# A change to a kernel

A Trainium2 kernel in raw Bass. Each change is traced through the code before it is run; then its result is given, and at the end why.

## The inputs

The reference program's inputs, by name, type and shape:

~~~text
x: float32 [4, 256, 128]
ctx_1024: float32 [4, 512, 128]
g_xattn: float32 [1]
g_ffn: float32 [1]
L0_xattn_Wq: float32 [1024, 128]
L0_xattn_bq: float32 [1024]
L0_xattn_Wk: float32 [1024, 128]
L0_xattn_bk: float32 [1024]
L0_xattn_Wv: float32 [1024, 128]
L0_xattn_bv: float32 [1024]
L0_xattn_Wo: float32 [128, 1024]
L0_xattn_bo: float32 [128]
L0_ffn_router_w: float32 [8, 128]
L0_ffn_w_gate: float32 [8, 128, 256]
L0_ffn_w_up: float32 [8, 128, 256]
L0_ffn_w_down: float32 [8, 256, 128]
L0_ffn_sw_gate: float32 [128, 256]
L0_ffn_sw_up: float32 [128, 256]
L0_ffn_sw_down: float32 [256, 128]
L0_ffn_gate_w: float32 [1, 128]
~~~

## The kernel

This version passes the check below. Parts that the changes do not touch are left out, as marked.

~~~python
from contextlib import ExitStack
import concourse.bass as bass
from concourse import mybir
P = 128
ALU = mybir.AluOpType
ACT = mybir.ActivationFunctionType
AX = mybir.AxisListType
F32 = mybir.dt.float32
F16 = mybir.dt.float16
BF16 = mybir.dt.bfloat16
ACT_SCALE = 4.0
W_SCALE = 16.0
PROJ_SCALE = ACT_SCALE * W_SCALE
ROW_SCALE = 2048.0
EPS = 1e-5
NEVER = 4.0
def flamingo_block(nc, xs, ctxT, small, wqkv, woT, bo, wffn, out):
    T, E = xs.shape
    HP = wqkv.shape[1]
    NB = 4
    L = T // NB
    S = ctxT.shape[1] // NB
    D = 64
    NT = T // P
    KT = S // P
    QT = L // P
    NE = wffn.shape[0]
    NR = NE - 1
    FT = 2
    UN = 2 * NB
    EXP_SCALE = 1.0 / (8.0 * PROJ_SCALE * PROJ_SCALE)
    HALF = T // 2
    assert E == P and L == 256 and S == 512 and T == 1024 and HP == 8 and NE == 9
    with ExitStack() as ctx:
        def sb(name, shape, dt):
            return ctx.enter_context(nc.sbuf_tensor(name, shape, dt))
        def sem(name):
            return ctx.enter_context(nc.semaphore(name))
# ... lines 39 to 41 left out
        xT_hi = sb("xT_hi", [P, T], F16)
        xT_lo = sb("xT_lo", [P, T], F16)
# ... lines 44 to 51 left out
        cols = sb("cols", [P, 2 + 3 * HP + NE], F32)
# ... lines 53 to 71 left out
        prob_sum = sb("prob_sum", [P, 4, L], F32)
# ... lines 73 to 90 left out
        sum_hi = sb("sum_hi", [P, 4, L], F16)
        sum_lo = sb("sum_lo", [P, 4, L], F16)
# ... lines 93 to 111 left out
        silu = probs[:, 0, :].rearrange("p (a b) -> p a b", a=2)
        hid = probs[:, 1, :].rearrange("p (a b) -> p a b", a=2)
        hid_hi = k_both[:, 0, :, :].rearrange("p a (f t) -> p a f t", f=FT)
        hid_lo = k_both[:, 1, :, :].rearrange("p a (f t) -> p a f t", f=FT)
        wf_hi = k_hi[:, 0:1536].rearrange("p (a b) -> p a b", a=2)
        wf_lo = k_lo[:, 0:1536].rearrange("p (a b) -> p a b", a=2)
        banks = [ctx.enter_context(nc.psum_tensor(f"bank{i}", [P, 512], F32)) for i in range(8)]
        near = [banks[0], banks[1]]
        score = [banks[2], banks[3]]
        outs = [banks[4], banks[5]]
# ... lines 122 to 133 left out
        GROUP = {(1, 0): 0, (1, 1): 1, (2, 0): 2, (2, 1): 3, (3, 0): 4, (3, 1): 5, (4, 0): 6, (5, 0): 7,
                 (6, 0): 8, (7, 0): 9}
        FIRST_ORDER = (2, 0, 3, 4, 5, 1, 6, 7, 8, 9)
        def loop_pairs(eng, body):
            body(0, 0, True, False)
            with eng.Fori(0, (HP - 2) // 2) as i:
                body(2 * i + 1, 1, False, False)
                body(2 * i + 2, 0, False, False)
            body(HP - 1, 1, False, True)
        def loop_experts(eng, body):
            body(0, 0, True, False)
            body(1, 1, False, False)
            with eng.Fori(0, (NE - 3) // 2) as i:
                body(2 * i + 2, 0, False, False)
                body(2 * i + 3, 1, False, False)
            body(NE - 1, 0, False, True)
        @block.sync
        def _(sp):
            xv = xs.rearrange("(t p) e -> p t e", p=P)
            def load_x(h):
                sp.dma_start(x_in[:, 4 * h:4 * h + 4, :], xv[:, 4 * h:4 * h + 4, :]).then_inc(s[f"x{h}_loaded"], 16)
            def load_ctx(n):
                sp.dma_start(ctx32[:, n * S:(n + 1) * S], ctxT[:, n * S:(n + 1) * S]).then_inc(s[f"ctx{n}_loaded"], 16)
# ... lines 157 to 168 left out
            for h in range(2):
                rows = slice(D * h, D * h + D)
                for half in (slice(0, D), slice(D, P)):
                    sp.dma_start(k_both[half, 0, h, 0:S], (k_hi if half.start == 0 else k_lo)[rows, 0:S]).then_inc(s[f"start_near{h}"], 16)
                    sp.dma_start(q_twice[half, 0, h, 0:HALF], q_hi[rows, 0:HALF]).then_inc(s[f"start_near{h}"], 16)
                sp.dma_start(k_row[0:D, 0, h, 0:S], k_hi[rows, 0:S]).then_inc(s[f"start_row{h}"], 16)
# ... lines 175 to 208 left out
            def load_expert(e, par):
                sp.wait_ge(s["wf_done"], 2 * e - 2)
                sp.dma_start(wf[:, par:par + 1, :], wffn[bass.ds(e, 1)].rearrange("e p f -> p e f")).then_inc(s[f"wf{par}_loaded"], 16)
# ... lines 212 to 216 left out
            for h in range(2):
                sp.wait_ge(s["summed"], 2 * NE - 1 + h)
                sp.dma_start(ov[:, 4 * h:4 * h + 4, :], x_mid[:, 4 * h:4 * h + 4, :]).then_inc(s["stored"], 16)
            sp.wait_ge(s["stored"], 32)
        @block.gpsimd
        def _(pool):
# ... lines 223 to 242 left out
            last.then_inc(s["consts"], 1)
            def low_sums(m, n):
                pool.wait_ge(s["sum_hi_done"], m + 1)
                slots = slice(n % 2 * 2, n % 2 * 2 + 2)
                pool.tensor_tensor(sum_lo[:, slots, :], prob_sum[:, slots, :], sum_hi[:, slots, :],
                                  ALU.subtract).then_inc(s["sum_lo_done"], 1)
            def low_o(m, hp, n):
                pool.wait_ge(s["oT_hi_done"], m + 1)
                pool.tensor_tensor(oT_lo[:, bass.ds(hp, 1), n * L:(n + 1) * L], o_norm[:, n % 2:n % 2 + 1, :],
                                   oT_hi[:, bass.ds(hp, 1), n * L:(n + 1) * L], ALU.subtract).then_inc(s["oT_done"], 1)
            def body(hp, par, first, last):
                for u in range(UN):
                    U, n, slot = hp * UN + u, u // 2, (u // 2) % 2 * 2 + u % 2
                    if u % 2 == 1 and (not first or n >= 1):
                        low_sums(4 * hp + n - 1, (n - 1) % 2)
                    if not first or u >= 1:
                        pool.wait_ge(s["sums_done"], U)
                    pool.wait_ge(s["probs_done"], 2 * U + 2)
                    pool.tensor_tensor(part_sum[:, :], probs[:, slot, 0:2 * L], probs[:, slot, 2 * L:4 * L],
                                       ALU.add).then_inc(s["sums_half"], 1)
                    pool.wait_ge(s["sums_half"], U + 1)
                    if u % 2 == 0 and (not first or n >= 2):
                        pool.wait_ge(s["sum_lo_done"], 4 * hp + n - 1)
                    pool.tensor_tensor(prob_sum[:, slot, :], part_sum[:, 0:L], part_sum[:, L:2 * L],
                                       ALU.add).then_inc(s["sums_done"], 1)
                    if u % 2 == 1:
                        if n >= 2:
                            low_o(4 * hp + n - 2, hp, n - 2)
                        elif not first:
                            low_o(4 * hp + n - 2, hp - 1, n + 2)
            loop_pairs(pool, body)
            low_sums(4 * HP - 1, 1)
            low_o(4 * HP - 2, HP - 1, 2)
            low_o(4 * HP - 1, HP - 1, 3)
            def expert(e, par, first, last):
                for c in range(4):
                    C, tc, ft = 4 * e + c, c // 2, c % 2
                    pool.wait_ge(s["hid_hi_done"], C + 1)
                    pool.tensor_tensor(hid_lo[:, par, ft, tc * 512:(tc + 1) * 512], hid[:, c % 2, :],
                                       hid_hi[:, par, ft, tc * 512:(tc + 1) * 512], ALU.subtract).then_inc(s["hid_lo_done"], 1)
            loop_experts(pool, expert)
        @block.scalar
        def _(act):
            act.dma_start(cols[:, :], small).then_inc(s["cols_loaded"], 16)
            act.wait_ge(s["cols_loaded"], 16)
            act.activation(tanh_g[:, :], g_col, ACT.Tanh).then_inc(s["tanh_done"], 1)
            act.preload_act_table_set("natural_log_exp_and_others")
            def split_w(hp, par):
                act.activation(w_hi[:, par:par + 1, :], w_qkv[:, bass.ds(hp, 1), :], ACT.Copy,
                               scale=W_SCALE).then_inc(s["w_hi_done"], 1)
            def rstd_guess(half, at):
                act.wait_ge(s["stats_done"], at + 1)
                act.activation(ln_var[:, 4 * half:4 * half + 4], mean_var[:, 4 * half:4 * half + 4, 1], ACT.Ln,
                               bias=eps_col[:, 0:1]).then_inc(s["ln_half"], 1)
                act.wait_ge(s["ln_half"], at + 1)
                act.activation(rstd0[:, 4 * half:4 * half + 4], ln_var[:, 4 * half:4 * half + 4], ACT.Exp,
                               scale=-0.5).then_inc(s["var_ready"], 1)
            def high_x(half, at):
                act.wait_ge(s["transposed"], at + 1)
                act.activation(xT_hi[:, half * HALF:(half + 1) * HALF], (outs if at < 2 else misc)[half][:, :],
                               ACT.Copy).then_inc(s["xT_hi_done"], 1)
            def high_ctx(n):
                act.wait_ge(s[f"ctx{n}_loaded"], 16)
                act.activation(ctx_hi[:, n * S:(n + 1) * S], ctx32[:, n * S:(n + 1) * S], ACT.Copy,
                               scale=ACT_SCALE).then_inc(s["ctx_hi_done"], 1)
            def evacuate(hp1, par1, j, g, first):
                act.wait_ge(s["projected"], 10 * hp1 + j + 1)
# ... lines 310 to 326 left out
            def place_shift(U, u, par, qt):
                act.wait_ge(s["shift_made"], 2 * U + qt + 1)
                at = u // 2 * L + qt * P
                act.activation(q_row[D:D + 1, par, u % 2, at:at + P], near[qt][D:D + 1, 0:P],
                               ACT.Copy).then_inc(s["shift_done"], 1)
            def reciprocal_guess(m, n, first=False):
                if not first:
                    act.wait_ge(s["psum_read"], m)
                act.wait_ge(s["pv_done"], m + 1)
                act.activation(ln_den[:, :], outs[n % 2][:, L:2 * L], ACT.Ln).then_inc(s["ln_done"], 1)
                act.wait_ge(s["ln_done"], m + 1)
                act.activation(rec_den[:, :], ln_den[:, :], ACT.Exp, scale=-1.0).then_inc(s["rec_done"], 1)
            def high_o(m, hp, n):
                act.wait_ge(s["div_done"], m + 1)
                act.activation(oT_hi[:, bass.ds(hp, 1), n * L:(n + 1) * L], o_norm[:, n % 2:n % 2 + 1, :],
                               ACT.Copy).then_inc(s["oT_hi_done"], 1)
# ... lines 343 to 359 left out
            evacuate(0, 0, 9, 9, True)
            def split_gate_up(e, par):
                act.wait_ge(s[f"wf{par}_loaded"], 8 * (e - par) + 16)
                act.activation(wf_hi[:, par, 0:512], wf[:, par, 0:512], ACT.Copy, scale=W_SCALE).then_inc(s["wf_hi_done"], 1)
            def split_down(par):
                act.activation(wf_hi[:, par, 512:768], wf[:, par, 512:768], ACT.Copy, scale=W_SCALE).then_inc(s["wf_hi_done"], 1)
            def high_sums(m, n):
                act.wait_ge(s["sums_done"], 2 * m + 2)
                slots = slice(n % 2 * 2, n % 2 * 2 + 2)
                act.activation(sum_hi[:, slots, :], prob_sum[:, slots, :], ACT.Copy).then_inc(s["sum_hi_done"], 1)
            def body(hp, par, first, last):
                for u in range(UN):
                    U, n, h = hp * UN + u, u // 2, u % 2
                    slot = n % 2 * 2 + h
                    if u == UN - 1 and first:
                        act.wait_ge(s["consts"], 7)
                    if u == 0 and not last:
                        if first:
                            act.wait_ge(s["w_rest_loaded"], 16)
                        split_w(hp + 1, 1 - par)
                    if first and u == 2:
                        act.wait_ge(s["wo_loaded"], 16)
                        act.activation(wo_hi[:, :, :], wo[:, :, :], ACT.Copy, scale=W_SCALE).then_inc(s["wo_hi_done"], 1)
                        act.activation(router_hi[:, :], router, ACT.Copy, scale=W_SCALE).then_inc(s["router_hi_done"], 1)
                    if last and u == 2:
                        act.wait_ge(s["k0_moved"], 32 * HP)
                        act.wait_ge(s["k1_moved"], 32 * HP)
                        act.wait_ge(s["row_moved"], 32 * HP)
                        split_gate_up(0, 0)
                        split_down(0)
                    for half in range(2):
                        if u < UN - 1:
                            place_shift(U + 1, u + 1, par, half)
                        elif not last:
                            place_shift(U + 1, 0, 1 - par, half)
                        act.wait_ge(s["scores_done"], 2 * U + half + 1)
                        if half == 0 and (not first or n >= 2):
                            act.wait_ge(s["values_done"], 4 * hp + n - 1)
                        act.activation(probs[:, slot, half * 512:(half + 1) * 512], score[half][:, :], ACT.Exp,
                                       scale=EXP_SCALE).then_inc(s["probs_done"], 1)
                        if not last and (u, half) in GROUP:
                            evacuate(hp + 1, 1 - par, GROUP[u, half], GROUP[u, half], False)
                        if (h, half) == (1, 0) and (not first or n >= 1):
                            high_sums(4 * hp + n - 1, (n - 1) % 2)
                        if not first or n >= 2:
                            if (h, half) == (0, 1):
                                reciprocal_guess(4 * hp + n - 2, n % 2, first and n == 2)
                        if (h, half) == (0, 0):
                            if n >= 3:
                                high_o(4 * hp + n - 3, hp, n - 3)
                            elif not first:
                                high_o(4 * hp + n - 3, hp - 1, n + 1)
            loop_pairs(act, body)
            reciprocal_guess(4 * HP - 2, 0)
            high_sums(4 * HP - 1, 1)
            high_o(4 * HP - 3, HP - 1, 1)
            high_o(4 * HP - 2, HP - 1, 2)
            reciprocal_guess(4 * HP - 1, 1)
            high_o(4 * HP - 1, HP - 1, 3)
            rstd_guess(0, 2)
            high_x(0, 2)
            rstd_guess(1, 3)
            act.preload_act_table_set("silu_and_others")
            def high_hidden(C, par, c):
                act.wait_ge(s["hid_done"], C + 1)
                act.activation(hid_hi[:, par, c % 2, (c // 2) * 512:(c // 2 + 1) * 512], hid[:, c % 2, :],
                               ACT.Copy).then_inc(s["hid_hi_done"], 1)
            def expert(e, par, first, last):
                for c in range(4):
                    C = 4 * e + c
                    act.wait_ge(s["gu_done"], C + 1)
                    if not first or c >= 2:
                        act.wait_ge(s["hid_done"], C - 1)
                    act.activation(silu[:, c % 2, :], score[c % 2][:, :], ACT.Silu, scale=1.0 / PROJ_SCALE).then_inc(s["silu_done"], 1)
                    if c == 0:
                        if not first:
                            high_hidden(C - 1, 1 - par, 3)
                        else:
                            high_x(1, 3)
                    else:
                        if c == 1 and not first:
                            act.wait_ge(s["down_done"], 2 * e - 2)
                        high_hidden(C - 1, par, c - 1)
                    if c == 1 and first:
                        act.wait_ge(s["route_exp"], 1)
                        act.activation(r_b[:, :, :], r_a[:, :, :], ACT.Exp).then_inc(s["route_act"], 1)
                        act.activation(gate_e[:, :], logits[:, :, NR], ACT.Exp, scale=-1.0).then_inc(s["route_act"], 1)
                        act.preload_act_table_set("silu_and_others")
                    if c == 1 and not last:
                        split_gate_up(e + 1, 1 - par)
                    if c == 3 and not last:
                        if not first:
                            act.wait_ge(s["down_done"], 2 * e)
                        split_down(1 - par)
            loop_experts(act, expert)
            high_hidden(4 * NE - 1, 0, 3)
        @block.vector
        def _(dve):
            dve.memset(eps_col[:, :], EPS)
            def layer_stats(src, tiles, at):
                for t in tiles:
                    dve.bn_stats(stats[:, t, :], src[:, t, :]).then_inc(s["stats_half"], 1)
# ... lines 462 to 465 left out
            def layer_norm(src, half, at):
                hs = slice(4 * half, 4 * half + 4)
                step = 3 * at
                dve.wait_ge(s["var_ready"], at + 1)
                dve.wait_ge(s["stats_done"], at + 1)
                dve.scalar_tensor_tensor(newton[:, hs], mean_var[:, hs, 1], EPS, rstd0[:, hs], ALU.add,
                                         ALU.mult).then_inc(s["rstd_done"], 1)
                dve.wait_ge(s["rstd_done"], step + 1)
                dve.scalar_tensor_tensor(newton2[:, hs], newton[:, hs], -0.5 * ACT_SCALE, rstd0[:, hs], ALU.mult,
                                         ALU.mult).then_inc(s["rstd_done"], 1)
                dve.wait_ge(s["rstd_done"], step + 2)
                dve.scalar_tensor_tensor(rstd[:, hs], newton2[:, hs], 1.5 * ACT_SCALE, rstd0[:, hs], ALU.add,
                                         ALU.mult).then_inc(s["rstd_done"], 1)
                dve.wait_ge(s["rstd_done"], step + 3)
                for t in range(4 * half, 4 * half + 4):
                    dve.tensor_scalar(x_norm[:, t, :], src[:, t, :], mean_var[:, t, 0:1], rstd[:, t:t + 1],
                                      ALU.subtract, ALU.mult).then_inc(s["normed"], 1)
            def low_x(half, at):
                dve.wait_ge(s["xT_hi_done"], at + 1)
                dve.tensor_tensor(xT_lo[:, half * HALF:(half + 1) * HALF], (outs if at < 2 else misc)[half][:, :],
                                  xT_hi[:, half * HALF:(half + 1) * HALF], ALU.subtract).then_inc(s["xT_done"], 1)
            def low_w(hp, par):
                dve.tensor_scalar(bias_pair[:, par:par + 1, :], bias_qk[:, bass.ds(hp, 1), :], PROJ_SCALE, None,
                                  ALU.mult).then_inc(s["bias_done"], 1)
                dve.wait_ge(s["w_hi_done"], hp + 1)
                dve.scalar_tensor_tensor(w_lo[:, par:par + 1, :], w_qkv[:, bass.ds(hp, 1), :], W_SCALE,
                                         w_hi[:, par:par + 1, :], ALU.mult, ALU.subtract).then_inc(s["w_done"], 1)
            def low_ctx(n):
                dve.wait_ge(s["ctx_hi_done"], n + 1)
                dve.scalar_tensor_tensor(ctx_lo[:, n * S:(n + 1) * S], ctx32[:, n * S:(n + 1) * S], ACT_SCALE,
                                         ctx_hi[:, n * S:(n + 1) * S], ALU.mult, ALU.subtract).then_inc(s["ctx_done"], 1)
            def low_part(hp1, par1, j, g):
                dve.wait_ge(s["hi_done"], 6 * hp1 + j + 1)
# ... lines 499 to 504 left out
                dve.scalar_tensor_tensor(lo[:, at:at + 512], misc[j % 2][:, :], b, hi[:, at:at + 512],
                                         ALU.add, ALU.subtract).then_inc(s["lo_done"], 1)
            def take_max(U, u, qt, first):
                dve.wait_ge(s["near_done"], 2 * U + qt + 1)
                if not first:
                    dve.wait_ge(s["shift_made"], 2 * U + qt - 3)
                dve.tensor_reduce(max_cols[:, u % 2, qt, D:D + 1], near[qt][:, :], AX.X, ALU.max).then_inc(s["max_done"], 1)
            def divide(m, n, first=False):
                if not first:
                    dve.wait_ge(s["div_done"], m)
                dve.wait_ge(s["rec_done"], m + 1)
                dve.tensor_tensor(den_rec[:, :], outs[n % 2][:, L:2 * L], rec_den[:, :], ALU.mult).then_inc(s["div_half"], 1)
                dve.tensor_tensor(o_rec[:, :], outs[n % 2][:, 0:L], rec_den[:, :], ALU.mult).then_inc(s["psum_read"], 1)
                dve.wait_ge(s["div_half"], m + 1)
                dve.wait_ge(s["psum_read"], m + 1)
                dve.scalar_tensor_tensor(o_norm[:, n % 2, :], den_rec[:, :], -2.0, o_rec[:, :], ALU.add,
                                         ALU.mult).then_inc(s["div_done"], 1)
            def low_gate_up(e, par):
                dve.wait_ge(s["wf_hi_done"], 2 * e + 1)
                dve.scalar_tensor_tensor(wf_lo[:, par, 0:512], wf[:, par, 0:512], W_SCALE, wf_hi[:, par, 0:512],
                                         ALU.mult, ALU.subtract).then_inc(s["wf_done"], 1)
            def low_down(e, par):
                dve.wait_ge(s["wf_hi_done"], 2 * e + 2)
                dve.scalar_tensor_tensor(wf_lo[:, par, 512:768], wf[:, par, 512:768], W_SCALE, wf_hi[:, par, 512:768],
                                         ALU.mult, ALU.subtract).then_inc(s["wf_done"], 1)
            dve.wait_ge(s["x0_loaded"], 16)
            layer_stats(x_in, range(0, 4), 0).then_inc(s["stats_done"], 1)
# ... lines 532 to 549 left out
            dve.scalar_tensor_tensor(bvw, wo[:, :, :], W_SCALE, bias_v.unsqueeze(2).broadcast_to([P, HP, P]),
                                     ALU.mult, ALU.mult).then_inc(s["bias_prod"], 1)
            dve.tensor_scalar(bo_row[:, :], bo_row[:, :], W_SCALE, None, ALU.mult).then_inc(s["bias_prod"], 1)
            dve.wait_ge(s["consts"], 4)
            for i in range(4):
                take_max(i // 2, i // 2, i % 2, True)
            dve.wait_ge(s["bias_sum"], 1)
            dve.tensor_scalar(bias_out[:, :], outs[0][:, 0:P], 1.0 / W_SCALE, None, ALU.mult).then_inc(s["bias_out_done"], 1)
            def body(hp, par, first, last):
                for u in range(UN):
                    U, n, h = hp * UN + u, u // 2, u % 2
                    if u == 0 and not last:
                        low_w(hp + 1, 1 - par)
                    if first and u == 1:
                        dve.wait_ge(s["tanh_done"], 1)
                        dve.wait_ge(s["bias_out_done"], 1)
                        dve.tensor_scalar(attn_gate[:, :], tanh_g[:, 0:1], -1.0 / (PROJ_SCALE * W_SCALE), None,
                                          ALU.mult).then_inc(s["gate_ready"], 1)
                        dve.scalar_tensor_tensor(x_mid[:, :, :], bias_out[:, :].unsqueeze(1).broadcast_to([P, NT, P]),
                                                 tanh_g[:, 0:1], x_in[:, :, :], ALU.mult, ALU.add).then_inc(s["mid_start"], 1)
                    if first and u == 4:
                        dve.wait_ge(s["wo_hi_done"], 1)
                        dve.scalar_tensor_tensor(wo_lo[:, :, :], wo[:, :, :], W_SCALE, wo_hi[:, :, :], ALU.mult,
                                                 ALU.subtract).then_inc(s["wo_done"], 1)
                        dve.wait_ge(s["router_hi_done"], 1)
                        dve.scalar_tensor_tensor(router_lo[:, :], router, W_SCALE, router_hi[:, :], ALU.mult,
                                                 ALU.subtract).then_inc(s["router_done"], 1)
                    if last and u == 4:
                        low_gate_up(0, 0)
                        low_down(0, 0)
                    for half in range(2):
                        if not (last and u >= UN - 2):
                            take_max(U + 2, u, half, False)
                        if not last and GROUP.get((u, half), 9) < 6:
                            low_part(hp + 1, 1 - par, GROUP[u, half], GROUP[u, half])
                        if (h, half) == (1, 0) and (not first or n >= 2):
                            if not first:
                                dve.wait_ge(s["oT_done"], 4 * hp + n - 3)
                            divide(4 * hp + n - 2, n % 2, first and n == 2)
            loop_pairs(dve, body)
            dve.wait_ge(s["oT_done"], 4 * HP - 3)
            divide(4 * HP - 2, 0)
            dve.wait_ge(s["oT_done"], 4 * HP - 2)
            divide(4 * HP - 1, 1)
            dve.wait_ge(s["gate_ready"], 1)
            dve.wait_ge(s["mid_start"], 1)
            def add_attention(quarter):
                qs = slice(2 * quarter, 2 * quarter + 2)
                dve.wait_ge(s["y_done"], quarter + 1)
                dve.scalar_tensor_tensor(x_mid[:, qs, :], banks[quarter][:, 0:2 * P].rearrange("p (a b) -> p a b", a=2), attn_gate[:, 0:1], x_mid[:, qs, :],
                                         ALU.mult, ALU.add).then_inc(s["attn_done"], 1)
                dve.wait_ge(s["attn_done"], quarter + 1)
                return layer_stats(x_mid, range(2 * quarter, 2 * quarter + 2), 8 + 2 * quarter)
            add_attention(0)
            add_attention(1).then_inc(s["stats_done"], 1)
            layer_norm(x_mid, 0, 2)
            add_attention(2)
            add_attention(3).then_inc(s["stats_done"], 1)
            low_x(0, 2)
            layer_norm(x_mid, 1, 3)
            count = [0]
            def link(ins):
                count[0] += 1
                ins.then_inc(s["route"], 1)
                dve.wait_ge(s["route"], count[0])
            def over_experts(col):
                return col[:, :].unsqueeze(2).broadcast_to([P, NT, NR])
            order = order_e[:, :].unsqueeze(1).broadcast_to([P, NT, NR])
            def route_logits():
                dve.wait_ge(s["logits_done"], 1)
                link(dve.tensor_scalar(logits[:, :, :], banks[0][:, 0:16 * NT].rearrange("p (t e) -> p t e", e=16)[:, :, 0:NE],
                                       1.0 / PROJ_SCALE, None, ALU.mult))
                link(dve.tensor_reduce(r_m[:, :], logits[:, :, 0:NR], AX.X, ALU.max))
                dve.tensor_tensor(r_a[:, :, :], logits[:, :, 0:NR], over_experts(r_m), ALU.subtract).then_inc(s["route_exp"], 1)
            def route_softmax():
                dve.wait_ge(s["route_act"], 2)
                link(dve.tensor_reduce(r_s[:, :], r_b[:, :, :], AX.X, ALU.add))
                link(dve.reciprocal(r_m[:, :], r_s[:, :]))
                link(dve.tensor_tensor(prob_e[:, :, :], r_b[:, :, :], over_experts(r_m), ALU.mult))
            def pick(dst, src):
                link(dve.tensor_reduce(r_m[:, :], src[:, :, :], AX.X, ALU.max))
                link(dve.tensor_tensor(r_a[:, :, :], src[:, :, :], over_experts(r_m), ALU.is_ge))
                link(dve.tensor_tensor(r_b[:, :, :], r_a[:, :, :], order, ALU.mult))
                link(dve.tensor_reduce(r_s[:, :], r_b[:, :, :], AX.X, ALU.max))
                link(dve.tensor_tensor(dst[:, :, :], r_b[:, :, :], over_experts(r_s), ALU.is_equal))
            def route_first():
                dve.wait_ge(s["consts"], 9)
                pick(first_e, prob_e)
                link(dve.scalar_tensor_tensor(r_c[:, :, :], first_e[:, :, :], -NEVER, prob_e[:, :, :], ALU.mult, ALU.add))
            def route_second():
                pick(r_a, r_c)
                link(dve.tensor_tensor(r_b[:, :, :], r_a[:, :, :], first_e[:, :, :], ALU.add))
                link(dve.tensor_tensor(mix[:, :, 0:NR], r_b[:, :, :], prob_e[:, :, :], ALU.mult))
            def route_gate():
                link(dve.tensor_scalar(r_s[:, :], gate_e[:, :], 1.0, None, ALU.add))
                link(dve.reciprocal(mix[:, :, NR], r_s[:, :]))
                dve.tensor_scalar(mix[:, :, :], mix[:, :, :], tanh_g[:, 1:2], 1.0 / (PROJ_SCALE * W_SCALE), ALU.mult,
                                  ALU.mult).then_inc(s["mix_done"], 1)
            def combine(at, e, yb):
                dve.wait_ge(s["down_done"], at + 1)
                for t in range(4):
                    last = dve.scalar_tensor_tensor(x_mid[:, 4 * yb + t, :], misc[yb][:, t * P:(t + 1) * P],
                                                    mix[:, 4 * yb + t, bass.ds(e, 1)], x_mid[:, 4 * yb + t, :],
                                                    ALU.mult, ALU.add)
                last.then_inc(s["summed"], 1)
            def expert(e, par, first, last):
                second = isinstance(e, int) and e == 1
                for c in range(4):
                    C = 4 * e + c
                    dve.wait_ge(s["silu_done"], C + 1)
                    if not first or c >= 2:
                        dve.wait_ge(s["hid_lo_done"], C - 1)
                    dve.tensor_tensor(hid[:, c % 2, :], outs[c % 2][:, :], silu[:, c % 2, :], ALU.mult).then_inc(s["hid_done"], 1)
                    if first and c == 0:
                        low_x(1, 3)
                    if first and c == 1:
                        route_logits()
                    if not first and c >= 2:
                        if second and c == 2:
                            dve.wait_ge(s["mix_done"], 1)
                        combine(2 * e - 2 + c - 2, e - 1, c - 2)
                    if c == 1 and not last:
                        low_gate_up(e + 1, 1 - par)
                    if first and c == 2:
                        route_softmax()
                    if c == 3 and not last:
                        low_down(e + 1, 1 - par)
                    if first and c == 3:
                        route_first()
                    if second and c == 0:
                        route_second()
                    if second and c == 1:
                        route_gate()
            loop_experts(dve, expert)
            combine(2 * NE - 2, NE - 1, 0)
            combine(2 * NE - 1, NE - 1, 1)
        @block.tensor
        def _(pe):
            def three(out_ap, lhs_hi, lhs_lo, rhs_hi, rhs_lo, start=True, stop=True):
                pe.matmul(out_ap, lhs_hi, rhs_hi, start=start, stop=False)
                pe.matmul(out_ap, lhs_hi, rhs_lo, start=False, stop=False)
                return pe.matmul(out_ap, lhs_lo, rhs_hi, start=False, stop=stop)
            def turn_x(half, at):
                for j in range(4):
                    pe.wait_ge(s["normed"], 4 * at + j + 1)
                    last = pe.transpose((outs if at < 2 else misc)[half][:, j * P:(j + 1) * P], x_norm[:, 4 * half + j, :], ident[:, :])
                last.then_inc(s["transposed"], 1)
# ... lines 697 to 720 left out
            def near_scores(u, par, qt):
                n, h = u // 2, u % 2
                cols = slice(n * L + qt * P, n * L + (qt + 1) * P)
                pe.matmul(near[qt][:, :], q_twice[:, par, h, cols], k_both[:, par, h, n * S:(n + 1) * S],
                          start=True, stop=True).then_inc(s["near_done"], 1)
            def turn_max(U, u, qt):
                pe.wait_ge(s["max_done"], 2 * U + qt + 1)
                pe.matmul(near[qt][:, 0:P], max_cols[:, u % 2, qt, :], neg_ident[:, :], start=True,
                          stop=True).then_inc(s["shift_made"], 1)
            def scores(U, u, par, half):
                n, h = u // 2, u % 2
# ... lines 732 to 739 left out
                last.then_inc(s["scores_done"], 1)
            def weigh_values(m, n, vpar, kt, guard):
                bank = outs[n % 2]
                if kt == 0:
                    pe.wait_ge(s["probs_done"], 4 * m + 4)
                    pe.wait_ge(s["v_done"], m + 1)
                    if guard:
                        pe.wait_ge(s["psum_read"], m - 1)
                for h in range(2):
                    last = pe.matmul(bank[D * h:D * h + D, 0:L], v_sb[:, vpar, n * KT + kt, D * h:D * h + D],
                                     probs[:, n % 2 * 2 + h, kt * L:(kt + 1) * L], start=(kt == 0), stop=(kt == 3))
                if kt == 3:
                    last.then_inc(s["values_done"], 1)
            def sum_probs(m, n):
                bank = outs[n % 2]
                pe.wait_ge(s["sum_hi_done"], m + 1)
                for h in range(2):
                    pe.matmul(bank[D * h:D * h + D, L:2 * L], ones16[:, :], sum_hi[:, n % 2 * 2 + h, :],
                              start=True, stop=False)
                pe.wait_ge(s["sum_lo_done"], m + 1)
                for h in range(2):
                    last = pe.matmul(bank[D * h:D * h + D, L:2 * L], ones16[:, :], sum_lo[:, n % 2 * 2 + h, :],
                                     start=False, stop=True)
                last.then_inc(s["pv_done"], 1)
            pe.wait_ge(s["consts"], 1)
            project(0, 0, 0, FIRST_ORDER[0], True)
            turn_x(0, 0)
            pe.wait_ge(s["xT_done"], 1)
            project(0, 0, 1, FIRST_ORDER[1], True)
            turn_x(1, 1)
            for j in range(2, 8):
                if FIRST_ORDER[j] == 1:
                    pe.wait_ge(s["xT_done"], 2)
                project(0, 0, j, FIRST_ORDER[j], True)
            pe.wait_ge(s["consts"], 6)
            pe.wait_ge(s["bias_prod"], 2)
            for hp in range(HP):
                pe.matmul(outs[0][:, 0:P], ones[:, :], bvw[:, hp, :], start=(hp == 0), stop=False)
            pe.matmul(outs[0][:, 0:P], ones[0:1, :], bo_row[:, :], start=False, stop=True).then_inc(s["bias_sum"], 1)
            project(0, 0, 8, FIRST_ORDER[8], True)
            pe.wait_ge(s["start_near0"], 64)
# ... lines 781 to 789 left out
            def body(hp, par, first, last):
                for u in range(UN):
                    U, n, h = hp * UN + u, u // 2, u % 2
                    for half in range(2):
                        if half == 0:
                            pe.wait_ge(s["shift_done"], 2 * U + 2)
                        if not first or u >= 1:
                            pe.wait_ge(s["probs_done"], 2 * U + half - 1)
                        if half == 0 and (u == 0 and not first or first and u == 2):
                            pe.wait_ge(s["row_moved"], 32 * hp + 32)
                        if first and u < 2 and half == 0:
                            pe.wait_ge(s[f"start_row{u}"], 32)
                        scores(U, u, par, half)
                        if not last and (u, half) in GROUP:
                            project(hp + 1, 1 - par, GROUP[u, half], GROUP[u, half], False)
                        if n >= 1:
                            if first and n == 1 and (h, half) == (0, 0):
                                pe.wait_ge(s["bias_out_done"], 1)
                            weigh_values(4 * hp + n - 1, n - 1, par, 2 * h + half, not first or n >= 3)
                        elif not first:
                            weigh_values(4 * hp + n - 1, NB - 1, 1 - par, 2 * h + half, True)
                        if (h, half) == (0, 1) and (not first or n >= 2):
                            sum_probs(4 * hp + n - 2, n % 2)
                        if not (last and u >= UN - 2):
                            pe.wait_ge(s["shift_done"], 2 * U + half + 3)
                            if u == UN - 2 and half == 0:
                                if first:
                                    pe.wait_ge(s["consts"], 8)
                                pe.wait_ge(s["q_moved"], 96 * hp + 192)
                                pe.wait_ge(s["k0_moved"], 32 * hp + 64)
                            if u == UN - 1 and half == 0:
                                pe.wait_ge(s["k1_moved"], 32 * hp + 64)
                            if first and half == 0:
                                if u < 2:
                                    pe.wait_ge(s[f"k{u}_moved"], 32)
                                if u == 2:
                                    pe.wait_ge(s["q_moved"], 96)
                            near_scores((u + 2) % UN, par if u < UN - 2 else 1 - par, half)
                        if half == 0:
                            if not (last and u == UN - 1):
                                turn_max(U + 1, (u + 1) % UN, 1)
                        elif not (last and u >= UN - 2):
                            turn_max(U + 2, (u + 2) % UN, 0)
            loop_pairs(pe, body)
            for kt in range(KT):
                weigh_values(4 * HP - 1, NB - 1, 1, kt, True)
                if kt == 0:
                    sum_probs(4 * HP - 2, 0)
            def project_out(t):
                pe.wait_ge(s["oT_done"], 4 * (HP - 1) + t // QT + 1)
                cols = slice(t * P, (t + 1) * P)
                for hp in range(HP):
                    last = three(banks[t // 2][:, (t % 2) * P:(t % 2 + 1) * P], oT_hi[:, hp, cols], oT_lo[:, hp, cols],
                                 wo_hi[:, hp, :], wo_lo[:, hp, :], start=(hp == 0), stop=(hp == HP - 1))
                if t % 2 == 1:
                    last.then_inc(s["y_done"], 1)
            pe.wait_ge(s["wo_done"], 1)
            project_out(0)
            sum_probs(4 * HP - 1, 1)
            for t in range(1, NT):
                project_out(t)
            turn_x(0, 2)
            def make_logits():
                pe.wait_ge(s["router_done"], 1)
                pe.wait_ge(s["attn_done"], 1)
                for t in range(NT):
                    if t == NT // 2:
                        pe.wait_ge(s["xT_done"], 4)
                    cols = slice(t * P, (t + 1) * P)
                    last = three(near[0][:, 16 * t:16 * t + NE], xT_hi[:, cols], xT_lo[:, cols], router_hi[:, :], router_lo[:, :])
                last.then_inc(s["logits_done"], 1)
            def gate_up(e, C, c, par, first):
                tc, ft = c // 2, c % 2
                if c == 0:
                    pe.wait_ge(s["wf_done"], 2 * e + 1)
                    if first:
                        pe.wait_ge(s["xT_done"], 3)
                if not first or c >= 2:
                    pe.wait_ge(s["hid_done"], C - 1)
                cols = slice(tc * 512, (tc + 1) * 512)
                g = slice(ft * P, (ft + 1) * P)
                u = slice((FT + ft) * P, (FT + ft + 1) * P)
                three(score[c % 2][:, :], wf_hi[:, par, g], wf_lo[:, par, g], xT_hi[:, cols], xT_lo[:, cols])
                three(outs[c % 2][:, :], wf_hi[:, par, u], wf_lo[:, par, u], xT_hi[:, cols],
                      xT_lo[:, cols]).then_inc(s["gu_done"], 1)
            def down(e, par, yb, first):
                if yb == 0:
                    pe.wait_ge(s["wf_done"], 2 * e + 2)
                pe.wait_ge(s["hid_lo_done"], 4 * e + 2 * yb + 2)
                if not first:
                    pe.wait_ge(s["summed"], 2 * e - 1 + yb)
                for t in range(4):
                    cols = slice((4 * yb + t) * P, (4 * yb + t + 1) * P)
                    for ft in range(FT):
                        d = slice((2 * FT + ft) * P, (2 * FT + ft + 1) * P)
                        last = three(misc[yb][:, t * P:(t + 1) * P], hid_hi[:, par, ft, cols], hid_lo[:, par, ft, cols],
                                     wf_hi[:, par, d], wf_lo[:, par, d], start=(ft == 0), stop=(ft == FT - 1))
                last.then_inc(s["down_done"], 1)
            def expert(e, par, first, last):
                second = not first and isinstance(e, int) and e == 1
                for c in range(4):
                    gate_up(e, 4 * e + c, c, par, first)
                    if c == 1 and first:
                        turn_x(1, 3)
                        make_logits()
                    if c in (1, 2) and not first:
                        down(e - 1, 1 - par, c - 1, second)
            loop_experts(pe, expert)
            down(NE - 1, 0, 0, False)
            down(NE - 1, 0, 1, False)
def kernel(x, ctx_1024, g_xattn, g_ffn, L0_xattn_Wq, L0_xattn_bq, L0_xattn_Wk, L0_xattn_bk, L0_xattn_Wv,
           L0_xattn_bv, L0_xattn_Wo, L0_xattn_bo, L0_ffn_router_w, L0_ffn_w_gate, L0_ffn_w_up, L0_ffn_w_down,
           L0_ffn_sw_gate, L0_ffn_sw_up, L0_ffn_sw_down, L0_ffn_gate_w):
    import numpy as np
    import concourse.bacc as bacc
    from concourse import mybir as mb
    from concourse.bass_utils import run_bass_kernel_spmd
    a = np.asarray
    x, c = a(x), a(ctx_1024)
    B, Lq, Em = x.shape
    pairs = L0_xattn_Wq.shape[0] // 128
    gate = np.concatenate([a(L0_ffn_w_gate), a(L0_ffn_sw_gate)[None]])
    up = np.concatenate([a(L0_ffn_w_up), a(L0_ffn_sw_up)[None]])
    down = np.concatenate([a(L0_ffn_w_down), a(L0_ffn_sw_down)[None]])
    n_e, F, _ = down.shape
    down = down.reshape(n_e, F // 128, 128, Em).transpose(0, 2, 1, 3).reshape(n_e, 128, -1)
    wqkv = np.stack([a(w).reshape(pairs, 128, Em).transpose(2, 0, 1) for w in (L0_xattn_Wq, L0_xattn_Wk, L0_xattn_Wv)], axis=2)
    data = {
        "xs": x.reshape(B * Lq, Em),
        "ctxT": c.reshape(-1, Em).T,
        "small": np.concatenate([
            np.broadcast_to(a(g_xattn).reshape(1, 1), (128, 1)), np.broadcast_to(a(g_ffn).reshape(1, 1), (128, 1)),
            np.stack([a(L0_xattn_bq).reshape(pairs, 128).T, a(L0_xattn_bk).reshape(pairs, 128).T], axis=2).reshape(128, -1),
            a(L0_xattn_bv).reshape(pairs, 128).T, np.concatenate([a(L0_ffn_router_w), a(L0_ffn_gate_w)]).T], axis=1),
        "wqkv": wqkv.reshape(Em, pairs, 3 * 128),
        "woT": a(L0_xattn_Wo).T,
        "bo": a(L0_xattn_bo).reshape(1, Em),
        "wffn": np.concatenate([gate, up, down], axis=2),
    }
    nc = bacc.Bacc("TRN2", target_bir_lowering=False, num_devices=1)
    arrays, args = {}, {}
    for name, value in data.items():
        value = np.ascontiguousarray(value)
        arrays[name] = value
        args[name] = nc.dram_tensor(name, value.shape, mb.dt.from_np(value.dtype), kind="ExternalInput").ap()
    y = nc.dram_tensor("y", (B * Lq, Em), mb.dt.float32, kind="ExternalOutput").ap()
    flamingo_block(nc, out=y, **args)
    result = run_bass_kernel_spmd(nc, [arrays], core_ids=[0])
    return result.results[0]["y"].reshape(B, Lq, Em)
~~~

## The check

Each version is built for the chip and then run in the instruction-level simulator with its race detector on. The run must end, and the outputs must be finite and agree with the reference within bounds. A version can fail by a data race, a semaphore race, a deadlock, NaN or inf, wrong values, a read of memory that it has not written, or a refusal by the build. The simulator fills memory that was never written with NaN and refuses most reads of bytes that still belong to an earlier tile. The race detector takes semaphore waits and drains, with what follows from them, as order. Queue order serves between TensorE's matmuls and transposes, except in the row-tile case below; on another engine it does not order a compute instruction's write after an earlier compute instruction's read, whatever the distance. It also counts as data races, when nothing orders them, two engines on one PSUM bank and 32-partition quadrant, reads included; two matmuls from different row tiles of one tiling mode into one bank and quadrant; and two Pool instructions in which different Q7 cores both read or both write the same 16 partitions, the cores being counted from each operand's start partition. A wait on an engine's compute instruction covers its earlier compute instructions. Most reads of SBUF or PSUM bytes last written under another tensor's name are refused, padding included.

## Change 1, to the kernel above

~~~diff
--- before.py
+++ after.py
@@ -140,6 +140,9 @@
                 body(2 * i + 1, 1, False, False)
                 body(2 * i + 2, 0, False, False)
             body(HP - 1, 1, False, True)
+        GU_BANKS = ((banks[2], banks[4]), (banks[3], banks[5]), (banks[0], banks[1]))
+        GU_SLOT = ((0, 1, 2, 1), (0, 2, 1, 2))
+        GU_BACK = (4, 3, 3, 2)
         def loop_experts(eng, body):
             body(0, 0, True, False)
             body(1, 1, False, False)
@@ -271,7 +274,6 @@
                         elif not first:
                             low_o(4 * hp + n - 2, hp - 1, n + 2)
             loop_pairs(pool, body)
-            low_sums(4 * HP - 1, 1)
             low_o(4 * HP - 2, HP - 1, 2)
             low_o(4 * HP - 1, HP - 1, 3)
             def expert(e, par, first, last):
@@ -385,8 +387,9 @@
                         act.wait_ge(s["k0_moved"], 32 * HP)
                         act.wait_ge(s["k1_moved"], 32 * HP)
                         act.wait_ge(s["row_moved"], 32 * HP)
-                        split_gate_up(0, 0)
-                        split_down(0)
+                        for e in range(2):
+                            split_gate_up(e, e)
+                            split_down(e)
                     for half in range(2):
                         if u < UN - 1:
                             place_shift(U + 1, u + 1, par, half)
@@ -410,9 +413,9 @@
                             elif not first:
                                 high_o(4 * hp + n - 3, hp - 1, n + 1)
             loop_pairs(act, body)
+            high_o(4 * HP - 3, HP - 1, 1)
             reciprocal_guess(4 * HP - 2, 0)
             high_sums(4 * HP - 1, 1)
-            high_o(4 * HP - 3, HP - 1, 1)
             high_o(4 * HP - 2, HP - 1, 2)
             reciprocal_guess(4 * HP - 1, 1)
             high_o(4 * HP - 1, HP - 1, 3)
@@ -430,7 +433,7 @@
                     act.wait_ge(s["gu_done"], C + 1)
                     if not first or c >= 2:
                         act.wait_ge(s["hid_done"], C - 1)
-                    act.activation(silu[:, c % 2, :], score[c % 2][:, :], ACT.Silu, scale=1.0 / PROJ_SCALE).then_inc(s["silu_done"], 1)
+                    act.activation(silu[:, c % 2, :], GU_BANKS[GU_SLOT[par][c]][0][:, :], ACT.Silu, scale=1.0 / PROJ_SCALE).then_inc(s["silu_done"], 1)
                     if c == 0:
                         if not first:
                             high_hidden(C - 1, 1 - par, 3)
@@ -445,11 +448,10 @@
                         act.activation(r_b[:, :, :], r_a[:, :, :], ACT.Exp).then_inc(s["route_act"], 1)
                         act.activation(gate_e[:, :], logits[:, :, NR], ACT.Exp, scale=-1.0).then_inc(s["route_act"], 1)
                         act.preload_act_table_set("silu_and_others")
-                    if c == 1 and not last:
+                    if c == 1 and not first and not last:
                         split_gate_up(e + 1, 1 - par)
-                    if c == 3 and not last:
-                        if not first:
-                            act.wait_ge(s["down_done"], 2 * e)
+                    if c == 3 and not first and not last:
+                        act.wait_ge(s["down_done"], 2 * e)
                         split_down(1 - par)
             loop_experts(act, expert)
             high_hidden(4 * NE - 1, 0, 3)
@@ -575,8 +577,9 @@
                         dve.scalar_tensor_tensor(router_lo[:, :], router, W_SCALE, router_hi[:, :], ALU.mult,
                                                  ALU.subtract).then_inc(s["router_done"], 1)
                     if last and u == 4:
-                        low_gate_up(0, 0)
-                        low_down(0, 0)
+                        for e in range(2):
+                            low_gate_up(e, e)
+                            low_down(e, e)
                     for half in range(2):
                         if not (last and u >= UN - 2):
                             take_max(U + 2, u, half, False)
@@ -589,6 +592,9 @@
             loop_pairs(dve, body)
             dve.wait_ge(s["oT_done"], 4 * HP - 3)
             divide(4 * HP - 2, 0)
+            dve.wait_ge(s["sum_hi_done"], 4 * HP)
+            dve.tensor_tensor(sum_lo[:, 2:4, :], prob_sum[:, 2:4, :], sum_hi[:, 2:4, :],
+                              ALU.subtract).then_inc(s["sum_lo_done"], 1)
             dve.wait_ge(s["oT_done"], 4 * HP - 2)
             divide(4 * HP - 1, 1)
             dve.wait_ge(s["gate_ready"], 1)
@@ -604,8 +610,8 @@
             add_attention(1).then_inc(s["stats_done"], 1)
             layer_norm(x_mid, 0, 2)
             add_attention(2)
+            low_x(0, 2)
             add_attention(3).then_inc(s["stats_done"], 1)
-            low_x(0, 2)
             layer_norm(x_mid, 1, 3)
             count = [0]
             def link(ins):
@@ -616,7 +622,7 @@
                 return col[:, :].unsqueeze(2).broadcast_to([P, NT, NR])
             order = order_e[:, :].unsqueeze(1).broadcast_to([P, NT, NR])
             def route_logits():
-                dve.wait_ge(s["logits_done"], 1)
+                dve.wait_ge(s["logits_done"], 2)
                 link(dve.tensor_scalar(logits[:, :, :], banks[0][:, 0:16 * NT].rearrange("p (t e) -> p t e", e=16)[:, :, 0:NE],
                                        1.0 / PROJ_SCALE, None, ALU.mult))
                 link(dve.tensor_reduce(r_m[:, :], logits[:, :, 0:NR], AX.X, ALU.max))
@@ -659,20 +665,21 @@
                     dve.wait_ge(s["silu_done"], C + 1)
                     if not first or c >= 2:
                         dve.wait_ge(s["hid_lo_done"], C - 1)
-                    dve.tensor_tensor(hid[:, c % 2, :], outs[c % 2][:, :], silu[:, c % 2, :], ALU.mult).then_inc(s["hid_done"], 1)
+                    dve.tensor_tensor(hid[:, c % 2, :], GU_BANKS[GU_SLOT[par][c]][1][:, :], silu[:, c % 2, :],
+                                      ALU.mult).then_inc(s["hid_done"], 1)
                     if first and c == 0:
                         low_x(1, 3)
                     if first and c == 1:
                         route_logits()
-                    if not first and c >= 2:
+                    if not first and not last and c >= 2:
                         if second and c == 2:
                             dve.wait_ge(s["mix_done"], 1)
                         combine(2 * e - 2 + c - 2, e - 1, c - 2)
-                    if c == 1 and not last:
+                    if c == 1 and not first and not last:
                         low_gate_up(e + 1, 1 - par)
                     if first and c == 2:
                         route_softmax()
-                    if c == 3 and not last:
+                    if c == 3 and not first and not last:
                         low_down(e + 1, 1 - par)
                     if first and c == 3:
                         route_first()
@@ -681,6 +688,8 @@
                     if second and c == 1:
                         route_gate()
             loop_experts(dve, expert)
+            combine(2 * NE - 4, NE - 2, 0)
+            combine(2 * NE - 3, NE - 2, 1)
             combine(2 * NE - 2, NE - 1, 0)
             combine(2 * NE - 1, NE - 1, 1)
         @block.tensor
@@ -831,10 +840,6 @@
                         elif not (last and u >= UN - 2):
                             turn_max(U + 2, (u + 2) % UN, 0)
             loop_pairs(pe, body)
-            for kt in range(KT):
-                weigh_values(4 * HP - 1, NB - 1, 1, kt, True)
-                if kt == 0:
-                    sum_probs(4 * HP - 2, 0)
             def project_out(t):
                 pe.wait_ge(s["oT_done"], 4 * (HP - 1) + t // QT + 1)
                 cols = slice(t * P, (t + 1) * P)
@@ -845,16 +850,23 @@
                     last.then_inc(s["y_done"], 1)
             pe.wait_ge(s["wo_done"], 1)
             project_out(0)
+            project_out(1)
+            sum_probs(4 * HP - 2, 0)
+            for kt in range(KT):
+                weigh_values(4 * HP - 1, NB - 1, 1, kt, True)
+            project_out(2)
             sum_probs(4 * HP - 1, 1)
-            for t in range(1, NT):
+            for t in range(3, NT - 1):
                 project_out(t)
             turn_x(0, 2)
-            def make_logits():
-                pe.wait_ge(s["router_done"], 1)
-                pe.wait_ge(s["attn_done"], 1)
-                for t in range(NT):
-                    if t == NT // 2:
-                        pe.wait_ge(s["xT_done"], 4)
+            project_out(NT - 1)
+            def make_logits(half):
+                if half == 0:
+                    pe.wait_ge(s["router_done"], 1)
+                    pe.wait_ge(s["attn_done"], 1)
+                else:
+                    pe.wait_ge(s["xT_done"], 4)
+                for t in range(4 * half, 4 * half + 4):
                     cols = slice(t * P, (t + 1) * P)
                     last = three(near[0][:, 16 * t:16 * t + NE], xT_hi[:, cols], xT_lo[:, cols], router_hi[:, :], router_lo[:, :])
                 last.then_inc(s["logits_done"], 1)
@@ -864,13 +876,18 @@
                     pe.wait_ge(s["wf_done"], 2 * e + 1)
                     if first:
                         pe.wait_ge(s["xT_done"], 3)
-                if not first or c >= 2:
-                    pe.wait_ge(s["hid_done"], C - 1)
+                if not first or c >= GU_BACK[c]:
+                    pe.wait_ge(s["hid_done"], C - GU_BACK[c] + 1)
+                if first and c == 1:
+                    pe.wait_ge(s["attn_done"], 4)
+                if first and c == 2:
+                    pe.wait_ge(s["route"], 1)
+                gate_bank, up_bank = GU_BANKS[GU_SLOT[par][c]]
                 cols = slice(tc * 512, (tc + 1) * 512)
                 g = slice(ft * P, (ft + 1) * P)
                 u = slice((FT + ft) * P, (FT + ft + 1) * P)
-                three(score[c % 2][:, :], wf_hi[:, par, g], wf_lo[:, par, g], xT_hi[:, cols], xT_lo[:, cols])
-                three(outs[c % 2][:, :], wf_hi[:, par, u], wf_lo[:, par, u], xT_hi[:, cols],
+                three(gate_bank[:, :], wf_hi[:, par, g], wf_lo[:, par, g], xT_hi[:, cols], xT_lo[:, cols])
+                three(up_bank[:, :], wf_hi[:, par, u], wf_lo[:, par, u], xT_hi[:, cols],
                       xT_lo[:, cols]).then_inc(s["gu_done"], 1)
             def down(e, par, yb, first):
                 if yb == 0:
@@ -890,11 +907,14 @@
                 for c in range(4):
                     gate_up(e, 4 * e + c, c, par, first)
                     if c == 1 and first:
+                        make_logits(0)
                         turn_x(1, 3)
-                        make_logits()
-                    if c in (1, 2) and not first:
+                        make_logits(1)
+                    if c in (1, 2) and not first and not last:
                         down(e - 1, 1 - par, c - 1, second)
             loop_experts(pe, expert)
+            down(NE - 2, 1, 0, False)
+            down(NE - 2, 1, 1, False)
             down(NE - 1, 0, 0, False)
             down(NE - 1, 0, 1, False)
 def kernel(x, ctx_1024, g_xattn, g_ffn, L0_xattn_Wq, L0_xattn_bq, L0_xattn_Wk, L0_xattn_bk, L0_xattn_Wv,
~~~

### Trace

1. Hunks in order.
 - GU_BANKS (2,4), (3,5), (0,1); GU_SLOT by parity; GU_BACK.
 - Pool loses `low_sums(4 * HP - 1, 1)`.
 - ACT splits experts 0 and 1 in the last pair, moves `high_o(29)` ahead, reads gate banks by slot, and drops the splits in expert 0.
 - DVE splits both low parts early, writes sum_lo slots 2:4 itself, moves `low_x(0, 2)` ahead of `add_attention(3)`, waits logits_done 2, reads up banks by slot, and defers expert 7's combines.
 - PE reorders project_out, sum_probs(30), weigh_values(31) and turn_x(0,2), halves make_logits, changes the gate_up waits, and defers down(7).

2. Is each reuse of a gate/up slot guarded? Slots are 0,1,2,1 for even experts and 0,2,1,2 for odd.
 - Even after odd: c=0 reuses C-4, c=1 (slot 1) the odd c=2 = C-3, c=2 (slot 2) the odd c=3 = C-3, c=3 C-2.
 - Odd after even: c=1 (slot 2) the even c=2 = C-3, c=2 (slot 1) the even c=3 = C-3, c=3 C-2.
 - `pe.wait_ge(s["hid_done"], C - GU_BACK[c] + 1)` asks for C-3, C-2, C-2, C-1, exactly those. For e=0 only c=3 waits, for 2; for e=1, C=4..7 wait for 1, 3, 4, 6.
 - hid(C) waits `silu_done` C+1, so hid_done also covers ACT's read of the gate bank.

3. First use of those banks.
 - Slot 0 (banks 2, 4): bank 2 holds y for tiles 4 and 5, read by add_attention(2). PE waits xT_done 3, which low_x(0,2) gives, now directly after add_attention(2) on DVE; a wait on it covers the earlier instruction. Bank 4 was last read by divide(30), earlier still.
 - Slot 1 (banks 3, 5): `pe.wait_ge(s["attn_done"], 4)` covers add_attention(3) on bank 3. Bank 5 was read by divide(31), and project_out(6) waited oT_done 32.
 - Slot 2 (banks 0, 1): bank 0 holds the logits; `pe.wait_ge(s["route"], 1)` is met by the first `link`, the tensor_scalar that reads bank 0. Bank 1 is covered by attn_done 4. Only DVE increments route.

4. Does the reordered start of the experts deadlock?
 - PE: turn_x(0,2) needs normed 9 to 12, from layer_norm(0,2), which needs stats_done 3 from add_attention(1), which needs y_done 2. Tiles up to 6 are already issued.
 - DVE: add_attention(2) needs y_done 3 (tile 5). low_x(0,2) needs xT_hi_done 3, from ACT after turn_x(0,2). add_attention(3) needs project_out(7), which PE issues after turn_x. No cycle.
 - Expert 0: c=0, then c=1 after attn_done 4, make_logits(0), turn_x(1,3) after layer_norm(1,3), make_logits(1) after xT_done 4. That comes from DVE after hid(0) and from ACT after silu(0), both needing only gu_done 1. DVE then does hid(1) and route_logits with logits_done 2, and PE proceeds to c=2. It closes.
 - c=2 reads xT columns 512 to 1023, for which xT_done 4 has been waited.

5. Halved logits: the 16-column groups of bank 0 run one after another, each finished before the next `start`, so the bit clear that the Trainium skill gives a first matmul harms no open group. turn_x(1,3) goes to misc, another bank. router_done and attn_done remain in half 0.

6. project_out(0), (1) now precede weigh_values(31). Is bank 0 free? The last shifts are read by place_shift(63), giving shift_done 128; PE at U=63 waits `2 * U + 2` = 128. take_max precedes turn_max through max_done. The same covers bank 1 for project_out(2). Bank 2 first comes at tile 4, after weigh_values(31) has waited probs_done 128.

7. The same places on the semaphores.
 - Tiles 0 and 1 wait oT_done 29: low_o(28) in Pool's u=5, high_o(28) on ACT in u=6. Reached inside the loop.
 - sum_probs(30) needs sum_hi_done 31 and sum_lo_done 31, both from the loop. weigh_values(31) needs psum_read 30, divide(29) in the loop.
 - Tile 2 waits oT_done 30: low_o(29) needs high_o(29), now first after ACT's loop, needing div_done 30 from the loop.
 - ACT: reciprocal_guess(30), high_sums(31), high_o(30), reciprocal_guess(31). DVE: divide(30), sum_lo, divide(31). sum_probs(31) needs sum_lo 32, then pv_done 32 frees reciprocal_guess(31). No cycle.
 - sum_probs(30) writes bank 4's upper half after weigh_values(30) ended in the loop, so no accumulation is cut.

8. Moved sum_lo writer. DVE waits `sum_hi_done` 32; ACT's high_sums(31) waited sums_done 64, so prob_sum is written.
 - Could the overwrite race PE's reads in sum_probs(29)? ACT passed pv_done 31 in reciprocal_guess(30) before high_sums(31), so those reads are finished, and so is Pool's old write that they waited on.
 - Could DVE's increment meet an earlier wait on sum_lo_done? Its last prior wait, 31 in sum_probs(30), lies before pv_done 31, hence before the DVE increment. At 32 all increments are needed. Pool's own waits stop at 30, in its loop before sums_done 64. No semaphore race. The operands are SBUF fp32 and fp16, legal on VectorE.

9. Early split of expert 1: wf_hi[1] is k_hi columns 768 to 1535, wf_lo[1] the same in k_lo. ACT has waited k0_moved, k1_moved and row_moved at 256, the full counts; DVE follows through wf_hi_done.
 - Order gate0, down0, gate1, down1 gives 1 to 4, matching `2 * e + 1` and `2 * e + 2`.
 - wf1_loaded must reach 16. The load for e=1 and its place on the SP queue are left out.
 - Expert 3's load waits wf_done 4, after both readers of wf[1], so it cannot feed the wait for 16.

10. Later splits: e=1, c=1 writes wf_hi[0] after gu_done 6, past gate_up(0); it waits wf0_loaded 32 and counts 5. split_down(0) waits down_done 2, and PE issues down(0,1) after gate_up c=2, before c=3. The last split runs in e=7, for expert 8.

11. Deferred tail. ACT in e=8, c=1 waits down_done 14, reached by down(6) within expert 7. down(7) uses parity 1, which expert 8 does not overwrite.
 - down(7,0) waits summed 13, given by combine(12). combine(14), (15), (16), (17) wait 15 to 18.
 - Does combine(16) read x_mid from combine(14) unordered on DVE? It waits down_done 17, from down(8,0), which waited summed 15, that is combine(14) complete. combine(17) follows summed 16 likewise. Stores wait 17 and 18.

12. Weighing: no fault found in the printed lines. The riskiest new access is gate_up c=2 of expert 0 writing bank 0 over the logits, closed by `pe.wait_ge(s["route"], 1)`; next is DVE's sum_lo write, closed through pv_done 31 and sum_hi_done 32. The remaining doubt is the unprinted SP order of expert 1's load. The forecast is a pass.

Verdict before the run: it passes the check (chance of passing: 88 in 100).

### Result

The version passed the check.

## Why change 1 passed

A near version failed with a data race:

~~~text
PsumBankConflict: PSUM bank conflict (core 0): PE WRITE(bank3) and the earlier DVE READ(bank3) both use PSUM bank 3, partitions 0-31, and nothing orders them: the earlier instruction is DVE instruction #361 and engine PE is only synchronized with DVE instructions through #360.
[cut]
~~~

From that version to this one:

~~~diff
--- before.py
+++ after.py
@@ -879,4 +879,6 @@
                 if not first or c >= GU_BACK[c]:
                     pe.wait_ge(s["hid_done"], C - GU_BACK[c] + 1)
+                if first and c == 1:
+                    pe.wait_ge(s["attn_done"], 4)
                 if first and c == 2:
                     pe.wait_ge(s["route"], 1)
~~~

The easiest place to break is expert 0, c=1. `GU_SLOT[0][1]` is 1, so the gate matmuls write bank 3, while `add_attention(3)` reads `banks[quarter]`, also bank 3, holding tiles 6 and 7.

Before the change, `low_x(0, 2)` followed `add_attention(3)`, so PE's `pe.wait_ge(s["xT_done"], 3)` at c=0 covered that read. The change puts `low_x(0, 2)` first, and the same wait stops short of it. No `hid_done` wait helps: at e=0, `c >= GU_BACK[c]` holds only for c=3. `pe.wait_ge(s["attn_done"], 4)` restores the order, since the fourth increment is on the reading instruction itself.

The near version lacks just those two lines. Its message names a PE write and an earlier DVE read of bank 3, with PE synchronized through #360. Likely #360 is `low_x(0, 2)` and #361 the `scalar_tensor_tensor` of `add_attention(3)`, which come next to each other in the DVE code; the message prints no source lines.

The deciding rule is in the message and in the Trainium skill's PSUM page: two engines on one bank and quadrant must be ordered. The page reports `PSUM_COLLISION` on trn2; the near version on a chip is not run.

The trace in hindsight. The forecast was right. Step 3 decided it: "`pe.wait_ge(s["attn_done"], 4)` covers add_attention(3) on bank 3", the very line the near version lacks. It also sets down that `xT_done` 3 now comes directly after add_attention(2). Step 12 ranks c=2 on bank 0 as riskiest; the near run exposes c=1 on bank 3, which step 3 had already closed.

Step 9 left the SP order of expert 1's load open; the run ended, which settles that doubt for the simulator. Steps 4 and 5 rest partly on left-out lines, `layer_stats` and the definition of `misc`. No second fault was named.

To carry over. When a consumer moves ahead of another read on its engine, recheck every wait on that consumer's semaphore that had also covered the moved-past read, and find which wait now orders the next PSUM write to that bank.
